# A change to a kernel

A Trainium2 kernel in Tile for eight cores. Each change is traced through the code before it is run; then its result is given, and at the end why.

## The inputs

From the reference program:

~~~python
kernel_name = 'mk_conv_attn_hybrid_d2_conv_nchw256_r2_5ba38e'
~~~

The reference program's inputs, by name, type and shape, before any split over the cores:

~~~text
x: bfloat16 [2, 128, 32, 32]
L0_conv_wq: bfloat16 [128, 128]
L0_conv_bq: bfloat16 [128]
L0_conv_wk: bfloat16 [128, 128]
L0_conv_bk: bfloat16 [128]
L0_conv_wv: bfloat16 [128, 128]
L0_conv_bv: bfloat16 [128]
L0_conv_gamma: bfloat16 [128]
L0_conv_beta: bfloat16 [128]
L1_attn_Wqkv: bfloat16 [128, 3072]
L1_attn_bqkv: bfloat16 [3072]
L1_attn_W0: bfloat16 [1024, 128]
L1_attn_b0: bfloat16 [128]
L1_ffn_Wr: bfloat16 [128, 8]
L1_ffn_br: bfloat16 [8]
L1_ffn_W1: bfloat16 [8, 128, 256]
L1_ffn_b1: bfloat16 [8, 256]
L1_ffn_W2: bfloat16 [8, 256, 128]
L1_ffn_b2: bfloat16 [8, 128]
L1_ffn_gamma: bfloat16 [128]
L1_ffn_beta: bfloat16 [128]
~~~

## The kernel

This version passes the check below.

~~~python
from contextlib import ExitStack
import numpy as np
import ml_dtypes
import concourse.bass as bass
from concourse import mybir
F32 = mybir.dt.float32
BF = mybir.dt.bfloat16
F16 = mybir.dt.float16
AX = mybir.AxisListType
ALU = mybir.AluOpType
ACT = mybir.ActivationFunctionType
GROUPS = [list(range(8))]
SCALE = 128 ** -0.5
NEG = -1.0e30
def input_shard_spec():
    return {"x": ("core_a", None, None, None)}
def conv_mask():
    m = np.arange(1024)[:, None]
    flat = np.arange(49)[None, :] * 1024 + m
    centre, tap = flat // 49, flat % 49
    y = centre // 32 + tap // 7 - 3
    x = centre % 32 + tap % 7 - 3
    ok = (y >= 0) & (y < 32) & (x >= 0) & (x < 32)
    mask = np.full((1024, 1024), NEG, np.float32)
    q = np.broadcast_to(m, flat.shape)
    mask[q[ok], (y * 32 + x)[ok]] = 0.0
    mask = mask.reshape(2, 4, 128, 1024).transpose(1, 2, 0, 3).reshape(4, 128, 2048)
    return mask.astype(ml_dtypes.bfloat16)
def spans(base, third):
    r0 = -(-(base - third) // 3)
    r1 = (base + 1023 - third) // 3
    return r0, r1 - r0 + 1, 3 * r0 + third - base
def pieces(r0, n):
    out, r = [], r0
    while r < r0 + n:
        m = min(r0 + n, (r // 512 + 1) * 512) - r
        out.append((r // 512 % 2, r // 1024 * 512 + r % 512, m, r - r0))
        r += m
    return out
def gather(tc, dst, src):
    gathers(tc, [(dst, src)])
def gathers(tc, pairs):
    with tc.collective(replica_groups=GROUPS, shared_outs=[d for d, _ in pairs], sems=len(pairs)) as cc:
        incs = [
            cc.remote_dma_broadcast_einops(d, s, remote_sem=sem, repeat="R p f -> S p R f")
            for (d, s), sem in zip(pairs, cc.sems)
        ]
        for (d, _), sem, inc in zip(pairs, cc.sems, incs):
            cc.wait_inc(sem, inc, acquire=[d])
def kernel(tc, ins, outs):
    nc = tc.nc
    ET = mybir.EngineType
    pid = nc.partition_id()
    qb = pid % 4
    img = pid // 4
    t_mask = nc.inline_tensor(conv_mask(), name="t_mask")
    tab_np = np.concatenate(
        [
            np.eye(128, dtype=np.float32),
            np.kron(np.eye(32), np.full((4, 4), 0.25)).astype(np.float32),
            np.eye(128).astype(ml_dtypes.bfloat16).view(np.float32),
            np.eye(128, dtype=np.float16).view(np.float32),
        ],
        axis=1,
    )
    t_tab = nc.inline_tensor(tab_np, name="t_tab")
    cls = np.zeros((3, 384), np.float16)
    cls[(1 + np.arange(384)) % 3, np.arange(384)] = 1
    t_cls = nc.inline_tensor(cls, name="t_cls")
    two = np.kron(np.eye(128, 2), np.ones((1, 256))).astype(ml_dtypes.bfloat16)
    t_two = nc.inline_tensor(two, name="t_two")
    with (
        tc.sbuf_pool(name="cst", bufs=1) as cst,
        tc.manual_schedule(engines={ET.PE, ET.DVE, ET.Activation, ET.Pool}),
        ExitStack() as rest,
        ExitStack() as banks,
    ):
        psm = rest.enter_context(tc.psum_pool(name="psm", bufs=2))
        pss = banks.enter_context(tc.psum_pool(name="pss", bufs=3))
        def big(name):
            return pss.tile([128, 1024], F32, name=name, tag="s")
        def bigh(name, dt):
            return pss.tile([128, 2048], dt, name=name, tag="s")
        def small(name, dt=F32):
            return psm.tile([128, 512 if dt is F32 else 1024], dt, name=name, tag="m")
        xt = cst.tile([128, 1024], BF, name="xt")
        xv = ins["x"][0].rearrange("c h w -> c (h w)")
        nc.sync.dma_start(out=xt[:, 0:512], in_=xv[:, 0:512])
        nc.scalar.dma_start(out=xt[:, 512:1024], in_=xv[:, 512:1024])
        wq = cst.tile([128, 128], BF, name="wq")
        wk = cst.tile([128, 128], BF, name="wk")
        wv = cst.tile([128, 128], BF, name="wv")
        nc.scalar.dma_start(out=wq[:], in_=ins["L0_conv_wq"][:, :])
        nc.scalar.dma_start(out=wk[:], in_=ins["L0_conv_wk"][:, :])
        tab = cst.tile([128, 384], F32, name="tab")
        nc.sync.dma_start(out=tab[:], in_=t_tab[:, :])
        id32 = tab[:, 0:128]
        grp_t = tab[:, 128:256]
        idbf = tab[:, 256:320].bitcast(BF)
        id16 = tab[:, 320:384].bitcast(F16)
        nc.scalar.dma_start(out=wv[:], in_=ins["L0_conv_wv"][:, :])
        nc.scalar.preload_act_table_set("natural_log_exp_and_others")
        mask = cst.tile([128, 2, 1024], BF, name="mask")
        nc.sync.dma_start(
            out=mask[:].rearrange("p t k -> p (t k)"),
            in_=t_mask[bass.ds(qb, 1), :, :].rearrange("o p f -> (o p) f"),
        )
        colv = cst.tile([128, 3], BF, name="colv")
        for i, nme in enumerate(("L0_conv_bq", "L0_conv_gamma", "L0_conv_beta")):
            nc.gpsimd.dma_start(out=colv[:, i : i + 1], in_=ins[nme][:].rearrange("(c o) -> c o", o=1))
        wqkv = cst.tile([128, 3, 128, 8], BF, name="wqkv")
        nc.sync.dma_start(out=wqkv[:].rearrange("c t d h -> c (t d h)"), in_=ins["L1_attn_Wqkv"][:, :])
        bqkv = cst.tile([128, 3, 8], BF, name="bqkv")
        nc.sync.dma_start(out=bqkv[:], in_=ins["L1_attn_bqkv"][:].rearrange("(t d h) -> d t h", t=3, h=8))
        w0 = cst.tile([128, 8, 128], BF, name="w0")
        nc.sync.dma_start(out=w0[:], in_=ins["L1_attn_W0"][:, :].rearrange("(d h) o -> d h o", h=8))
        b0b = cst.tile([128, 128], BF, name="b0b")
        nc.sync.dma_start(out=b0b[:], in_=ins["L1_attn_b0"][:].partition_broadcast(128))
        clsm = cst.tile([3, 384], F16, name="clsm")
        nc.sync.dma_start(out=clsm[:], in_=t_cls[:, :])
        w1 = cst.tile([128, 8, 256], BF, name="w1")
        nc.sync.dma_start(out=w1[:], in_=ins["L1_ffn_W1"][:, :, :].rearrange("e d f -> d e f"))
        w2 = cst.tile([128, 8, 2, 2, 128], BF, name="w2")
        nc.sync.dma_start(out=w2[:, :, :, 0, :], in_=ins["L1_ffn_W2"][:, :, :].rearrange("e (k f) d -> f e k d", k=2))
        b1r = cst.tile([128, 8, 128], BF, name="b1r")
        twot = cst.tile([128, 512], BF, name="twot")
        nc.sync.dma_start(out=twot[:], in_=t_two[:, :])
        b2 = cst.tile([1, 8, 128], BF, name="b2")
        nc.sync.dma_start(out=b2[:], in_=ins["L1_ffn_b2"][:, :].rearrange("(o e) d -> o e d", o=1))
        wr = cst.tile([128, 8], BF, name="wr")
        nc.sync.dma_start(out=wr[:], in_=ins["L1_ffn_Wr"][:, :])
        brb = cst.tile([128, 8], BF, name="brb")
        nc.sync.dma_start(out=brb[:], in_=ins["L1_ffn_br"][:].partition_broadcast(128))
        fcol = cst.tile([128, 2], BF, name="fcol")
        nc.sync.dma_start(out=fcol[:, 0:1], in_=ins["L1_ffn_gamma"][:].rearrange("(c o) -> c o", o=1))
        nc.sync.dma_start(out=fcol[:, 1:2], in_=ins["L1_ffn_beta"][:].rearrange("(c o) -> c o", o=1))
        zw = cst.tile([128, 512], BF, name="zw")
        nc.vector.memset(zw[:], 0.0)
        eps5 = cst.tile([128, 1], F32, name="eps5")
        nc.vector.memset(eps5[:], 1e-5)
        ones32 = cst.tile([128, 1], F32, name="ones32")
        nc.vector.memset(ones32[:], 1.0)
        yc0 = cst.tile([128, 2, 256], F16, name="yc0")
        yc = yc0[:, :, 0:128]
        r9 = cst.tile([128, 3, 9], F32, name="r9")
        nc.vector.memset(r9[:], -4.0)
        neg1 = cst.tile([1, 128], BF, name="neg1")
        nc.vector.memset(neg1[:], -1.0)
        ones128 = cst.tile([128, 128], BF, name="ones128")
        nc.vector.memset(ones128[:], 1.0)
        xqb = cst.tile([128, 256], BF, name="xqb")
        for t in range(2):
            nc.gpsimd.tensor_copy(xqb[:, t * 128 : t * 128 + 128], xt[:, bass.ds(qb * 128 + t * 512, 128)])
        ltm = cst.tile([128, 3, 2048], F16, name="ltm")
        ones16 = cst.tile([128, 1], F16, name="ones16")
        nc.vector.memset(ones16[:], 1.0)
        nc.gpsimd.memset(ltm[:].rearrange("c t m -> c (t m)").bitcast(F32), 0.0)
        nc.gpsimd.memset(b1r[:].rearrange("p a b -> p (a b)").bitcast(F32), 0.0)
        nc.gpsimd.memset(yc0[:].rearrange("p a b -> p (a b)").bitcast(F32), 0.0)
        nc.sync.dma_start(out=b1r[0:2, :, :], in_=ins["L1_ffn_b1"][:, :].rearrange("e (k f) -> k e f", k=2))
        wh = cst.tile([128, 3, 128], BF, name="wh")
        nc.gpsimd.tensor_copy(wh[:].unsqueeze(3), wqkv[:, :, :, bass.ds(pid, 1)])
        bh = cst.tile([128, 3], BF, name="bh")
        nc.gpsimd.tensor_copy(bh[:].unsqueeze(2), bqkv[:, :, bass.ds(pid, 1)])
        w0h = cst.tile([128, 128], BF, name="w0h")
        nc.gpsimd.tensor_copy(w0h[:].unsqueeze(1), w0[:, bass.ds(pid, 1), :])
        bh32 = cst.tile([128, 3], F32, name="bh32")
        nc.gpsimd.tensor_copy(bh32[:], bh[:])
        bhs = cst.tile([128, 3], F32, name="bhs")
        nc.gpsimd.tensor_scalar(bhs[:], bh[:], SCALE, None, ALU.mult)
        x1b = cst.tile([128, 2, 128], F32, name="x1b")
        mine = cst.tile([128, 256], F16, name="mine")
        lt = [cst.tile([128, 8, 128], F16, name=f"lt{t}") for t in range(2)]
        ltf = [lt[t][:].rearrange("c r f -> c (r f)") for t in range(2)]
        wv16 = cst.tile([128, 3, 128], F16, name="wv16")
        bw16 = cst.tile([3, 128], F16, name="bw16")
        s_t = [big("s0"), big("s1")]
        def warm(n, dst):
            for _ in range(n):
                nc.tensor.matmul(dst, lhsT=zw[:, 0:128], rhs=zw[:], start=True, stop=True)
        def fill(n, dst):
            for _ in range(n):
                nc.tensor.matmul(dst, lhsT=zw[:, 0:128], rhs=zw[:, 0:128], start=True, stop=True)
        warm(8, s_t[1][:, 0:512])
        gt_ps = small("gt_ps")
        nc.tensor.matmul(gt_ps[:, 0:128], lhsT=wq[:], rhs=wk[:], start=True, stop=True)
        nc.tensor.matmul(gt_ps[:, 128:129], lhsT=wk[:], rhs=colv[:, 0:1], start=True, stop=True)
        st = cst.tile([128, 2, 6], F32, name="st")
        nc.vector.bn_stats(st[:, 0, :], xt[:, 0:512])
        nc.vector.bn_stats(st[:, 1, :], xt[:, 512:1024])
        mv = cst.tile([128, 2], F32, name="mv")
        nc.vector.bn_aggr(mv[:], st[:].rearrange("p a b -> p (a b)"))
        nc.vector.scalar_tensor_tensor(mv[:, 1:2], mv[:, 0:1], mv[:, 0:1], mv[:, 1:2], ALU.mult, ALU.add)
        gs_ps = small("gs_ps")
        nc.tensor.matmul(gs_ps[:, 0:2], lhsT=grp_t, rhs=mv[:], start=True, stop=True)
        gv = cst.tile([128, 3], F32, name="gv")
        nc.vector.scalar_tensor_tensor(
            gv[:, 0:1], gs_ps[:, 0:1], gs_ps[:, 0:1], eps5[:], ALU.mult, ALU.subtract, reverse1=True
        )
        nc.vector.tensor_copy(gv[:, 2:3], gs_ps[:, 0:1])
        rs = cst.tile([128, 1], F32, name="rs")
        nc.scalar.activation(gv[:, 1:2], gs_ps[:, 1:2], ACT.Ln, bias=gv[:, 0:1])
        nc.scalar.activation(rs[:], gv[:, 1:2], ACT.Exp, scale=-0.5)
        def masked(t, hf):
            sl = slice(hf * 512, hf * 512 + 512)
            nc.tensor.matmul(s_t[t][:, sl], lhsT=idbf, rhs=mask[:, t, sl], start=True, stop=False)
        wvt_ps = bigh("wvt_ps", BF)
        nc.tensor.transpose(wvt_ps[:, 0:128], wv[:], idbf)
        wvr = cst.tile([128, 128], F16, name="wvr")
        bg = cst.tile([128, 2], F32, name="bg")
        nc.vector.tensor_copy(bg[:, 0:1], gt_ps[:, 128:129])
        xqn = cst.tile([128, 256], F32, name="xqn")
        nc.vector.tensor_scalar(xqn[:], xqb[:], gv[:, 2:3], None, ALU.subtract)
        gt32 = cst.tile([128, 128], F32, name="gt32")
        nc.scalar.mul(gt32[:], gt_ps[:, 0:128], rs[:])
        nc.scalar.mul(wvr[:], wvt_ps[:, 0:128], rs[:])
        nc.vector.tensor_tensor(bg[:, 1:2], bg[:, 0:1], rs[:], ALU.mult)
        warm(2, s_t[1][:, 0:512])
        masked(0, 0)
        masked(0, 1)
        g_ps = [small(f"g_ps{t}")[:, 0:128] for t in range(2)]
        for t in range(2):
            nc.tensor.matmul(g_ps[t], lhsT=gt32[:], rhs=xqn[:, t * 128 : t * 128 + 128], start=True, stop=True)
        g_hi = cst.tile([128, 2, 128], F16, name="g_hi")
        nc.vector.tensor_scalar(g_hi[:, 0, :], g_ps[0], bg[:, 0:1], rs[:], ALU.add, ALU.mult)
        nc.scalar.activation(g_hi[:, 1, :], g_ps[1], ACT.Identity, bias=bg[:, 1:2], scale=rs[:])
        def logits(g, t):
            for hf in range(2):
                sl = slice(hf * 512, hf * 512 + 512)
                nc.tensor.matmul(s_t[t][:, sl], lhsT=g[:, t, :], rhs=xt[:, sl], start=False, stop=True)
        v16 = cst.tile([128, 8, 128], F16, name="v16")
        v_ps = big("v_ps")
        for kt in range(8):
            nc.tensor.matmul(
                v_ps[:, kt * 128 : kt * 128 + 128], lhsT=xt[:, kt * 128 : kt * 128 + 128], rhs=wvr[:], start=True, stop=True
            )
        nc.scalar.copy(v16[:].rearrange("p a b -> p (a b)"), v_ps[:])
        logits(g_hi, 0)
        masked(1, 0)
        masked(1, 1)
        logits(g_hi, 1)
        p16 = cst.tile([128, 2, 1024], F16, name="p16")
        pt16 = cst.tile([128, 2, 1024], F16, name="pt16")
        sm = cst.tile([128, 2, 4], F32, name="sm")
        dg = cst.tile([128, 2, 128], F16, name="dg")
        pt_ps = [None, None]
        def vmax(t):
            nc.vector.tensor_reduce(sm[:, t, 0:1], s_t[t][:], axis=AX.X, op=ALU.max, negate=True)
        def pexp(t):
            nc.scalar.activation(p16[:, t, :], s_t[t][:], ACT.Exp, bias=sm[:, t, 0:1], accum_out=sm[:, t, 1:2])
        def pdiag(t):
            nc.vector.reciprocal(sm[:, t, 2:3], sm[:, t, 1:2])
            nc.vector.tensor_scalar(dg[:, t, :], id16, sm[:, t, 2:3], None, ALU.mult)
        def ptr(t):
            pt_ps[t] = [big(f"pt_ps{t}{h}") for h in range(2)]
            for kt in range(8):
                nc.tensor.matmul(
                    pt_ps[t][kt // 4][:, kt % 4 * 128 : kt % 4 * 128 + 128],
                    lhsT=p16[:, t, kt * 128 : kt * 128 + 128],
                    rhs=dg[:, t, :],
                    start=True,
                    stop=True,
                )
        def pt_evac(t):
            (nc.scalar.copy if t == 0 else nc.vector.tensor_copy)(pt16[:, t, 0:512], pt_ps[t][0][:, 0:512])
            nc.scalar.copy(pt16[:, t, 512:1024], pt_ps[t][1][:, 0:512])
        def pv(t):
            for kt in range(8):
                nc.tensor.matmul(
                    o_ps[t],
                    lhsT=v16[:, kt, :],
                    rhs=pt16[:, t, kt * 128 : kt * 128 + 128],
                    start=kt == 0,
                    stop=kt == 7,
                )
        vmax(0)
        vmax(1)
        warm(6, big("idle0")[:, 0:512])
        pexp(0)
        pexp(1)
        pdiag(0)
        ptr(0)
        pdiag(1)
        whT_ps = small("whT_ps", BF)
        for t in range(3):
            nc.tensor.transpose(whT_ps[:, t * 128 : t * 128 + 128], wh[:, t, :], idbf)
        whT = cst.tile([128, 3, 128], BF, name="whT")
        pt_evac(0)
        nc.scalar.copy(whT[:].rearrange("p a b -> p (a b)"), whT_ps[:, 0:384])
        ptr(1)
        pt_evac(1)
        o_ps = [small(f"o_ps{t}")[:, 0:128] for t in range(2)]
        pv(0)
        st6 = cst.tile([128, 2, 6], F32, name="st6")
        nc.vector.bn_stats(st6[:, 0, :], o_ps[0])
        pv(1)
        nc.vector.bn_stats(st6[:, 1, :], o_ps[1])
        st96 = cst.tile([128, 8, 12], F32, name="st96")
        gather(tc, st96[:], st6[:].rearrange("p a b -> p (a b)"))
        for e in (0, 4):
            nc.vector.tensor_scalar(w2[:, e : e + 4, :, 1, :], w2[:, e : e + 4, :, 0, :], -1.0, None, ALU.mult)
        gb32 = cst.tile([128, 2], F32, name="gb32")
        nc.vector.tensor_copy(gb32[:], fcol[:])
        br4 = cst.tile([128, 8], F32, name="br4")
        nc.vector.tensor_scalar(br4[:], brb[:], 0.25, None, ALU.mult)
        fc32 = cst.tile([128, 4], F32, name="fc32")
        nc.vector.tensor_copy(fc32[:, 0:2], colv[:, 1:3])
        x1 = cst.tile([128, 2, 128], F32, name="x1")
        xT_ps = [big(f"xT_ps{t}")[:, 0:128] for t in range(2)]
        for t in range(2):
            nc.tensor.matmul(xT_ps[t], lhsT=xqb[:, t * 128 : t * 128 + 128], rhs=idbf, start=True, stop=False)
        idle = big("idle")
        wv_ps = idle[:, 0:512]
        for t in range(3):
            nc.tensor.matmul(wv_ps[:, t * 128 : t * 128 + 128], lhsT=whT[:, t, :], rhs=w0h[:], start=True, stop=True)
        nc.tensor.matmul(wv_ps[0:3, 384:512], lhsT=bh[:], rhs=w0h[:], start=True, stop=True)
        warm(6, idle[:, 512:1024])
        bmv = cst.tile([128, 2], F32, name="bmv")
        nc.vector.bn_aggr(bmv[:], st96[:].rearrange("p a b -> p (a b)"))
        bq = cst.tile([128, 3], F32, name="bq")
        nc.scalar.activation(bq[:, 0:1], bmv[:, 1:2], ACT.Ln, bias=eps5[:])
        nc.scalar.activation(bq[:, 1:2], bq[:, 0:1], ACT.Exp, scale=-0.5)
        nc.vector.tensor_scalar(bq[:, 2:3], bmv[:, 0:1], fc32[:, 0:1], -1.0, ALU.mult, ALU.mult)
        ab = cst.tile([128, 2], F32, name="ab")
        nc.vector.scalar_tensor_tensor(ab[:, 1:2], bq[:, 2:3], bq[:, 1:2], fc32[:, 1:2], ALU.mult, ALU.add)
        nc.vector.tensor_scalar(ab[:, 0:1], bq[:, 1:2], fc32[:, 0:1], None, ALU.mult)
        nc.scalar.activation(x1[:, 0, :], o_ps[0], ACT.Relu, bias=ab[:, 1:2], scale=ab[:, 0:1])
        nc.vector.tensor_scalar(x1[:, 1, :], o_ps[1], ab[:, 0:1], ab[:, 1:2], ALU.mult, ALU.add)
        nc.vector.tensor_scalar(x1[:, 1, :], x1[:, 1, :], 0.0, None, ALU.max)
        nc.scalar.copy(bw16[:], wv_ps[0:3, 384:512])
        nc.scalar.copy(wv16[:].rearrange("p a b -> p (a b)"), wv_ps[:, 0:384])
        ls = cst.tile([128, 2, 6], F32, name="ls")
        lmv = cst.tile([128, 2, 2], F32, name="lmv")
        for t in range(2):
            nc.tensor.matmul(xT_ps[t], lhsT=x1[:, t, :], rhs=id32, start=False, stop=True)
        lr = cst.tile([128, 2, 2], F32, name="lr")
        lt16 = cst.tile([128, 2, 128], F16, name="lt16")
        dl = cst.tile([128, 2, 128], F16, name="dl")
        ltT_ps = [small(f"ltT_ps{t}")[:, 0:128] for t in range(2)]
        def lstats(t):
            nc.vector.bn_stats(ls[:, t, :], xT_ps[t])
            nc.vector.bn_aggr(lmv[:, t, :], ls[:, t, :])
            nc.scalar.activation(lr[:, 0, t : t + 1], lmv[:, t, 1:2], ACT.Ln, bias=eps5[:])
            nc.scalar.activation(lr[:, 1, t : t + 1], lr[:, 0, t : t + 1], ACT.Exp, scale=-0.5)
        def lcentre(t):
            nc.vector.tensor_scalar(lt16[:, t, :], xT_ps[t], lmv[:, t, 0:1], None, ALU.subtract)
        def ldiag(t):
            nc.vector.tensor_scalar(dl[:, t, :], id16, lr[:, 1, t : t + 1], None, ALU.mult)
            nc.tensor.matmul(ltT_ps[t], lhsT=lt16[:, t, :], rhs=dl[:, t, :], start=True, stop=True)
        fill(20, idle[:, 512:640])
        lstats(0)
        lcentre(0)
        lstats(1)
        ldiag(0)
        nc.scalar.copy(mine[:, 0:128], ltT_ps[0])
        lcentre(1)
        ldiag(1)
        nc.vector.tensor_copy(mine[:, 128:256], ltT_ps[1])
        bias_ps = small("bias_ps")
        for i in range(3):
            nc.tensor.matmul(
                bias_ps[:, i * 128 : i * 128 + 128], lhsT=clsm[:, i * 128 : i * 128 + 128], rhs=bw16[:], start=True, stop=True
            )
        bias_t = cst.tile([128, 6, 128], F16, name="bias_t")
        nc.scalar.copy(bias_t[:, 0:3, :].rearrange("p a b -> p (a b)"), bias_ps[:, 0:384])
        nc.gpsimd.tensor_copy(bias_t[:, 3:6, :], bias_t[:, 0:3, :])
        warm(3, idle[:, 512:1024])
        gathers(tc, [(lt[t][:], mine[:, t * 128 : t * 128 + 128]) for t in range(2)])
        for t in range(2):
            nc.vector.tensor_tensor(x1b[:, t, :], xT_ps[t], b0b[:], ALU.add)
        x1T_ps = big("x1T_ps")
        for t in range(2):
            nc.tensor.transpose(x1T_ps[:, t * 128 : t * 128 + 128], x1b[:, t, :], id32)
        x1bT = cst.tile([128, 256], F32, name="x1bT")
        x1bTb = cst.tile([128, 256], F32, name="x1bTb")
        nc.vector.tensor_copy(x1bT[:], x1T_ps[:, 0:256])
        nc.gpsimd.tensor_scalar(x1bTb[:], x1bT[:], gb32[:, 1:2], None, ALU.add)
        sw_ps = big("sw_ps")
        nc.tensor.matmul(sw_ps[:, 0:8], lhsT=ones128[:], rhs=wr[:], start=True, stop=True)
        swr = cst.tile([128, 8], F32, name="swr")
        nc.vector.tensor_copy(swr[:], sw_ps[:, 0:8])
        send = [cst.tile([128, 8, 128], BF, name=f"send{i}") for i in range(2)]
        recv = [cst.tile([128, 8, 128], BF, name=f"recv{i}") for i in range(2)]
        q16 = cst.tile([128, 2, 1024], F16, name="q16")
        k16 = cst.tile([128, 2, 1024], F16, name="k16")
        u16 = cst.tile([128, 4, 4, 128], BF, name="u16")
        md = cst.tile([128, 8, 128], F16, name="md")
        nm = cst.tile([128, 16], F32, name="nm")
        den = cst.tile([128, 16], F32, name="den")
        at = cst.tile([128, 16, 3], F32, name="at")
        dj = cst.tile([128, 128], F16, name="dj")
        pe16 = [cst.tile([128, 1024], F16, name=f"pe16_{i}") for i in range(4)]
        def q_evac(b, t, ps):
            r0, n, n0 = spans(1024 * b, t)
            nc.scalar.activation(q16[:, b, n0 : n0 + 3 * n - 2 : 3], ps[:, 0:n], ACT.Identity, bias=bh32[:, t : t + 1])
        def k_evac(b, t, ps):
            r0, n, n0 = spans(2048 + 1024 * b, t)
            nc.vector.tensor_scalar(
                k16[:, b, n0 : n0 + 3 * n - 2 : 3], ps[:, 0:n], bh32[:, t : t + 1], SCALE, ALU.add, ALU.mult
            )
        def ka_evac(b, t, ps):
            r0, n, n0 = spans(2048 + 1024 * b, t)
            nc.scalar.activation(
                k16[:, b, n0 : n0 + 3 * n - 2 : 3], ps[:, 0:n], ACT.Identity, bias=bhs[:, t : t + 1], scale=SCALE
            )
        def proj(base, t, ps):
            r0, n, n0 = spans(base, t)
            for h, o, m, d in pieces(r0, n):
                nc.tensor.matmul(ps[:, d : d + m], lhsT=wh[:, t, :], rhs=ltf[h][:, o : o + m], start=True, stop=True)
        for t in range(3):
            m0 = (t - 1) % 3
            n = len(range(m0, 2048, 3))
            r0 = 1365 + (1 + m0) // 3
            for h, o, m, d in pieces(r0, n):
                a = m0 + 3 * d
                nc.gpsimd.tensor_copy(ltm[:, t, a : a + 3 * m - 2 : 3], ltf[h][:, o : o + m])
        tiles = [(half, b, b * 8 + 4 * half + i) for half in range(2) for b in range(2) for i in range(4)]
        sc = [None] * 16
        u_ps = [None] * 4
        def score(k):
            _, b, tl = tiles[k]
            lo = (tl - b * 8) * 128
            sc[k] = big(f"sc{k}")
            for hf in range(2):
                sl = slice(hf * 512, hf * 512 + 512)
                nc.tensor.matmul(sc[k][:, sl], lhsT=k16[:, b, lo : lo + 128], rhs=q16[:, b, sl], start=True, stop=True)
        def value(k):
            g, i = k // 4, k % 4
            tl = tiles[k][2]
            if i == 0:
                u_ps[g] = small(f"u_ps{g}")
            dst = u_ps[g][:, i * 128 : i * 128 + 128]
            for t in range(3):
                nc.tensor.matmul(dst, lhsT=ltm[:, t, tl * 128 : tl * 128 + 128], rhs=wv16[:, t, :], start=t == 0, stop=t == 2)
        def vmax2(k):
            nc.vector.tensor_reduce(nm[:, k : k + 1], sc[k][:], axis=AX.X, op=ALU.max, negate=True)
        def exp2(k):
            nc.scalar.activation(pe16[k % 4][:], sc[k][:], ACT.Exp, bias=nm[:, k : k + 1], accum_out=den[:, k : k + 1])
        def own(k):
            _, b, tl = tiles[k]
            lo = (tl - b * 8) * 128
            return pe16[k % 4][:, lo : lo + 128]
        e_ps = [None] * 4
        def pick(k):
            g, i = k // 4, k % 4
            nc.gpsimd.tensor_tensor(md[:, k % 8, :], own(k), id16, ALU.mult)
        def picked(g):
            e_ps[g] = small(f"e_ps{g}")
            for i in range(4):
                nc.tensor.matmul(e_ps[g][:, i : i + 1], lhsT=md[:, (4 * g + i) % 8, :], rhs=ones16[:], start=True, stop=True)
        def u_evac(g):
            c0 = tiles[4 * g][2] % 3
            if g == 3:
                nc.vector.tensor_tensor(
                    u16[:, g, :, :], u_ps[g][:].rearrange("p (a b) -> p a b", a=4), bias_t[:, c0 : c0 + 4, :], ALU.add
                )
                return
            nc.scalar.copy(u16[:, g, :, :].rearrange("p a b -> p (a b)"), u_ps[g][:])
            nc.gpsimd.tensor_tensor(u16[:, g, :, :], u16[:, g, :, :], bias_t[:, c0 : c0 + 4, :], ALU.add)
        def weigh0(g):
            nc.vector.reciprocal(at[:, 4 * g : 4 * g + 4, 0], den[:, 4 * g : 4 * g + 4])
        def weigh(g):
            half, b, g0 = g // 2, g % 2, g * 4
            nc.vector.tensor_tensor(at[:, g0 : g0 + 4, 1], e_ps[g][:, 0:4], at[:, g0 : g0 + 4, 0], ALU.mult)
            nc.gpsimd.tensor_tensor(
                send[half][:, b * 4 : b * 4 + 4, :],
                u16[:, g, :, :],
                at[:, g0 : g0 + 4, 1:2].to_broadcast([128, 4, 128]),
                ALU.mult,
            )
        def weigh_last(k):
            nc.vector.scalar_tensor_tensor(dj[:], own(k), 1.0, id16, ALU.mult, ALU.mult, accum_out=at[:, k, 1:2])
        def inverse(k0, k1):
            nc.vector.reciprocal(at[:, k0:k1, 0], den[:, k0:k1])
        def deliver(k):
            eng = nc.gpsimd if k < 14 else nc.vector
            eng.tensor_scalar(
                send[1][:, k - 8, :], u16[:, 3, k - 12, :], at[:, k, 0:1], at[:, k, 1:2], ALU.mult, ALU.mult
            )
        def exchange(half):
            with tc.collective(replica_groups=GROUPS, shared_outs=[recv[half][:]], sems=1) as cc:
                inc = cc.remote_dma_broadcast_einops(
                    recv[half][:], send[half][:], remote_sem=cc.sems[0], rearrange="R p S f -> S p R f"
                )
                cc.wait_inc(cc.sems[0], inc, acquire=[recv[half][:]])
        kk = [big(f"kk{i}") for i in range(3)]
        kp = {}
        qp = {}
        for half, key in enumerate(("k00", "k01", "k02", "k11", "q02", "q01")):
            (qp if key[0] == "q" else kp)[key[1:]] = kk[half // 2][:, half % 2 * 512 : half % 2 * 512 + 512]
        def kproj(b, t):
            if f"{b}{t}" not in kp:
                kp[f"{b}{t}"] = small(f"kp{b}{t}")
            proj(2048 + 1024 * b, t, kp[f"{b}{t}"])
        def qproj(b, t):
            if f"{b}{t}" not in qp:
                qp[f"{b}{t}"] = small(f"qp{b}{t}")
            proj(1024 * b, t, qp[f"{b}{t}"])
        def qe(b, t):
            q_evac(b, t, qp[f"{b}{t}"])
        def ke(b, t, to=k_evac):
            to(b, t, kp[f"{b}{t}"])
        qproj(0, 0)
        kproj(1, 0)
        qproj(0, 1)
        qproj(0, 2)
        kproj(1, 1)
        qe(0, 0)
        qe(0, 1)
        ke(1, 0)
        qe(0, 2)
        for t in range(3):
            kproj(0, t)
        ke(0, 0)
        ke(0, 1)
        ke(0, 2, ka_evac)
        ke(1, 1)
        qproj(1, 0)
        qproj(1, 1)
        score(0)
        qe(1, 0)
        qe(1, 1)
        qproj(1, 2)
        kproj(1, 2)
        score(1)
        qe(1, 2)
        ke(1, 2, ka_evac)
        score(2)
        after = {2: (0, 1), 3: (2, 3), 5: (4, 5), 6: (6, 7), 8: (8, 9), 9: (10, 11), 11: (12, 13), 12: (14, 15)}
        for k in range(16):
            if k == 15:
                weigh_last(12)
            vmax2(k)
            exp2(k)
            if k < 12:
                pick(k)
            if k in (5, 9, 13):
                picked(k // 4 - 1)
            for j in after.get(k, ()):
                value(j)
            if k + 3 < 16:
                score(k + 3)
            if k in (4, 7, 10):
                u_evac(k // 3 - 1)
            if k in (5, 9, 13):
                weigh0(k // 4 - 1)
            if k in (7, 11, 15):
                weigh(k // 4 - 1)
            if k == 11:
                exchange(0)
            if k == 13:
                warm(5, big("idle2")[:, 0:512])
        t2s = [small(f"t2s{t}") for t in range(2)]
        t2_ps = [t2s[t][:, 0:128] for t in range(2)]
        for t in range(2):
            nc.tensor.matmul(t2_ps[t], lhsT=id32, rhs=x1b[:, t, :], start=True, stop=False)
        inverse(12, 15)
        u_evac(3)
        deliver(12)
        weigh_last(13)
        deliver(13)
        weigh_last(14)
        inverse(15, 16)
        weigh_last(15)
        deliver(14)
        deliver(15)
        exchange(1)
        banks.close()
        t2T = cst.tile([128, 256], BF, name="t2T")
        t2Tb = cst.tile([128, 256], F32, name="t2Tb")
        dr = cst.tile([128, 2, 128], F16, name="dr")
        rb = cst.tile([128, 2, 128], BF, name="rb")
        pc = cst.tile([128, 2, 8], BF, name="pc")
        lr3 = cst.tile([128, 2], F32, name="lr3")
        ls3 = cst.tile([128, 2, 6], F32, name="ls3")
        lm3 = cst.tile([128, 2, 2], F32, name="lm3")
        ln3 = cst.tile([128, 2], F32, name="ln3")
        xxT = cst.tile([128, 256], F16, name="xxT")
        dmy = cst.tile([1, 1], F32, name="dmy")
        p3 = banks.enter_context(tc.psum_pool(name="p3", bufs=1, reuse_waits="tile"))
        def bank(name, tag, bufs):
            return p3.tile([128, 512], F32, name=name, tag=tag, bufs=bufs)
        h_ps = [None] * 8
        def bias1(e):
            if h_ps[e] is None:
                h_ps[e] = bank(f"h_ps{e}", "h", 4)
            nc.tensor.matmul(h_ps[e][:], lhsT=b1r[:, e, :], rhs=twot[:], start=True, stop=False)
        t2T_ps = bank("t2T_ps", "y", 1)
        xxT_ps = bank("xxT_ps", "x", 1)
        def resid(t):
            for r in range(8):
                nc.tensor.matmul(t2_ps[t], lhsT=idbf, rhs=recv[t][:, r, :], start=False, stop=r == 7)
        def resid_t(t):
            sl = slice(t * 128, t * 128 + 128)
            for r in range(8):
                nc.tensor.matmul(t2T_ps[:, sl], lhsT=recv[t][:, r, :], rhs=idbf, start=r == 0, stop=r == 7)
        def norm(t):
            sl = slice(t * 128, t * 128 + 128)
            nc.vector.bn_stats(ls3[:, t, :], t2_ps[t])
            nc.vector.bn_aggr(lm3[:, t, :], ls3[:, t, :])
            nc.scalar.activation(ln3[:, t : t + 1], lm3[:, t, 1:2], ACT.Ln, bias=eps5[:])
            nc.scalar.activation(lr3[:, t : t + 1], ln3[:, t : t + 1], ACT.Exp, scale=-0.5)
            nc.vector.tensor_scalar(yc[:, t, :], t2_ps[t], lm3[:, t, 0:1], None, ALU.subtract)
            nc.vector.tensor_tensor(t2T[:, sl], t2T_ps[:, sl], x1bT[:, sl], ALU.add)
            nc.scalar.activation(rb[:, t, :], ln3[:, t : t + 1].to_broadcast([128, 128]), ACT.Exp, scale=-0.5)
        def scaled(t):
            nc.vector.tensor_scalar(dr[:, t, :], id16, lr3[:, t : t + 1], None, ALU.mult)
        def logit(t):
            sl = slice(t * 128, t * 128 + 128)
            nc.tensor.matmul(t2s[0][:, 128 + 8 * t : 136 + 8 * t], lhsT=t2T[:, sl], rhs=wr[:], start=True, stop=True)
            nc.vector.scalar_tensor_tensor(
                pc[:, t, :], swr[:], lm3[:, t, 0:1], t2s[0][:, 128 + 8 * t : 136 + 8 * t], ALU.mult, ALU.subtract
            )
        def xpose(t):
            sl = slice(t * 128, t * 128 + 128)
            nc.tensor.matmul(xxT_ps[:, sl], lhsT=yc[:, t, :], rhs=dr[:, t, :], start=True, stop=True)
            nc.vector.tensor_copy(xxT[:, sl], xxT_ps[:, sl])
        resid(0)
        resid_t(0)
        norm(0)
        scaled(0)
        h_ps[2] = bank("h_ps2", "h", 4)
        warm(4, h_ps[2][:])
        bias1(0)
        resid(1)
        resid_t(1)
        norm(1)
        nc.scalar.activation(dmy[:], ones32[0:1, :], ACT.Gelu)
        logit(0)
        xpose(0)
        bias1(1)
        scaled(1)
        logit(1)
        bias1(2)
        xpose(1)
        fill(2, t2s[1][:, 256:384])
        for t in range(2):
            nc.tensor.matmul(t2s[0][:, 160:168], lhsT=rb[:, t, :], rhs=pc[:, t, :], start=t == 0, stop=t == 1)
        bias1(3)
        pl = cst.tile([128, 8], F32, name="pl")
        nc.vector.scalar_tensor_tensor(pl[:], t2s[0][:, 160:168], -1.0 / 1024, br4[:], ALU.mult, ALU.add)
        fill(4, t2s[1][:, 256:384])
        pls = cst.tile([128, 8, 8], F32, name="pls")
        gather(tc, pls[:], pl[:])
        hh = cst.tile([128, 8, 2, 256], BF, name="hh")
        def expert(e):
            if e >= 4:
                bias1(e)
            for k in range(2):
                nc.tensor.matmul(
                    h_ps[e][:, k * 256 : k * 256 + 256],
                    lhsT=w1[:, e, k * 128 : k * 128 + 128],
                    rhs=xxT[:],
                    start=False,
                    stop=k == 1,
                )
            nc.scalar.activation(hh[:, e, :, :].rearrange("p a b -> p (a b)"), h_ps[e][:], ACT.Gelu)
        lg = cst.tile([128, 2, 8], F32, name="lg")
        rt = cst.tile([128, 16], F32, name="rt")
        th = cst.tile([128, 4, 16], F32, name="th")
        for e in range(6):
            expert(e)
            if e == 1:
                nc.vector.tensor_reduce(lg[:], pls[:].rearrange("p (i r) e -> p i e r", i=2), axis=AX.X, op=ALU.add)
                nc.vector.tensor_reduce(rt[:, 0:2], lg[:], axis=AX.X, op=ALU.max)
                nc.vector.tensor_tensor(lg[:], lg[:], rt[:, 0:2].unsqueeze(2).to_broadcast([128, 2, 8]), ALU.subtract)
                nc.scalar.activation(th[:, 0, :], lg[:].rearrange("p a b -> p (a b)"), ACT.Tanh, scale=0.5)
        nc.vector.tensor_scalar(th[:, 1, :], th[:, 0, :], -1.0, 1.0, ALU.mult, ALU.add)
        rc = r9[:, 0:2, :]
        nc.vector.reciprocal(rc[:, :, 0:8], th[:, 1, :].rearrange("p (a b) -> p a b", a=2))
        nc.vector.tensor_reduce(rt[:, 2:4], rc, axis=AX.X, op=ALU.add)
        nc.vector.reciprocal(rt[:, 4:6], rt[:, 2:4])
        ex = cst.tile([128, 2, 8], F32, name="ex")
        nc.vector.scalar_tensor_tensor(
            ex[:], rc[:, :, 0:8], 0.5, rt[:, 4:6].unsqueeze(2).to_broadcast([128, 2, 8]), ALU.subtract, ALU.mult
        )
        ld = cst.tile([128, 2, 8], F32, name="ld")
        nc.vector.tensor_tensor(ld[:, 0, :], ex[:, 0, :], ex[:, 1, :], ALU.add)
        nc.vector.reciprocal(ld[:, 1, :], ld[:, 0, :])
        vt = cst.tile([128, 16], F32, name="vt")
        vd = cst.tile([128, 8], F32, name="vd")
        idx = cst.tile([128, 8], mybir.dt.uint32, name="idx")
        nc.vector.scalar_tensor_tensor(
            vt[:, 0:8].unsqueeze(1), ld[:, 1:2, :], 1024.0 / 320.0, ex[:, bass.ds(img, 1), :], ALU.min, ALU.mult
        )
        nc.vector.max(vt[:, 8:16], vt[:, 0:8])
        nc.vector.max_index(idx[:], vt[:, 8:16], vt[:, 0:8])
        nc.vector.tensor_scalar(vd[:], vt[:, 8:16], vt[:, 8:9], None, ALU.subtract)
        expert(6)
        nc.scalar.activation(th[:, 3, 0:8], vd[:], ACT.Tanh, scale=0.5 * 320.0 / 1024.0)
        expert(7)
        sd_ps = [bank(f"sd_ps{t}", "h", 4) for t in range(2)]
        s_ps = [sd_ps[t][:, 0:128] for t in range(2)]
        d_ps = [sd_ps[t][:, 128:256] for t in range(2)]
        for t in range(2):
            nc.tensor.matmul(sd_ps[t][:, 0:256], lhsT=dr[:, t, :], rhs=yc0[:, t, :], start=True, stop=False)
        why = "an index of max_index over 8 values"
        _, top = nc.values_load_multi_w_load_instructions(
            idx[0:1, 0:2], engines=(ET.PE,), min_val=0, max_val=7, skip_runtime_bounds_check_because=why
        )
        e0, e1 = (bass.ds(v, 1) for v in top)
        nc.vector.tensor_tensor(t2Tb[:], t2T_ps[:, 0:256], x1bTb[:], ALU.add)
        e2 = cst.tile([128, 4, 8], F32, name="e2")
        nc.vector.tensor_scalar(e2[:, 0, :], th[:, 3, 0:8], -1.0, 1.0, ALU.mult, ALU.add)
        nc.vector.reciprocal(r9[:, 2, 0:8], e2[:, 0, :])
        nc.vector.tensor_reduce(rt[:, 7:8], r9[:, 2, :], axis=AX.X, op=ALU.add)
        nc.vector.tensor_scalar(e2[:, 1, 0:1], r9[:, 2, 0:1], r9[:, 2, 1:2], 0.5, ALU.subtract, ALU.mult)
        nc.vector.reciprocal(rt[:, 8:9], rt[:, 7:8])
        nc.scalar.activation(e2[:, 2, 0:1], e2[:, 1, 0:1], ACT.Tanh, scale=rt[:, 8:9])
        lso = cst.tile([128, 2, 6], F32, name="lso")
        lmo = cst.tile([128, 2, 2], F32, name="lmo")
        lno = cst.tile([128, 2], F32, name="lno")
        lro = cst.tile([128, 2], F32, name="lro")
        z = cst.tile([128, 2, 128], F16, name="z")
        dz = cst.tile([128, 2, 128], F16, name="dz")
        fin = cst.tile([128, 256], BF, name="fin")
        zs = cst.tile([128, 2, 128], F32, name="zs")
        ss = cst.tile([128, 2, 128], F32, name="ss")
        def biases(t):
            for dst, sign, e in ((d_ps[t], neg1[:], e1), (s_ps[t], ones128[0:1, :], e1), (d_ps[t], ones128[0:1, :], e0)):
                nc.tensor.matmul(dst, lhsT=sign, rhs=b2[:, e, :].rearrange("p o f -> p (o f)"), start=False, stop=False)
        def experts(t):
            sl = slice(t * 128, t * 128 + 128)
            for k in range(2):
                nc.tensor.matmul(
                    d_ps[t],
                    lhsT=hh[:, e0, k, sl].rearrange("p o f -> p (o f)"),
                    rhs=w2[:, e0, k, 0, :].rearrange("p o f -> p (o f)"),
                    start=False,
                    stop=False,
                )
            for k in range(2):
                nc.tensor.matmul(
                    sd_ps[t][:, 0:256],
                    lhsT=hh[:, e1, k, sl].rearrange("p o f -> p (o f)"),
                    rhs=w2[:, e1, k, :, :].rearrange("p o s f -> p (o s f)"),
                    start=False,
                    stop=k == 1,
                )
        def settle(t):
            (nc.scalar.copy if t else nc.vector.tensor_copy)(ss[:, t, :], s_ps[t])
        def mix(t):
            nc.vector.scalar_tensor_tensor(zs[:, t, :], d_ps[t], e2[:, 3, 0:1], ss[:, t, :], ALU.mult, ALU.add)
        def moments(t):
            nc.vector.bn_stats(lso[:, t, :], zs[:, t, :])
        def rstd(t):
            nc.vector.bn_aggr(lmo[:, t, :], lso[:, t, :])
            nc.scalar.activation(lno[:, t : t + 1], lmo[:, t, 1:2], ACT.Ln, bias=eps5[:])
            nc.scalar.activation(lro[:, t : t + 1], lno[:, t : t + 1], ACT.Exp, scale=-0.5)
        def centre(t):
            nc.gpsimd.tensor_scalar(z[:, t, :], zs[:, t, :], lmo[:, t, 0:1], None, ALU.subtract)
        def spread(t):
            nc.vector.tensor_scalar(dz[:, t, :], id16, lro[:, t : t + 1], None, ALU.mult)
        def finish(t):
            sl = slice(t * 128, t * 128 + 128)
            zT = small(f"zT{t}")[:, 0:128]
            nc.tensor.matmul(zT, lhsT=z[:, t, :], rhs=dz[:, t, :], start=True, stop=True)
            nc.vector.scalar_tensor_tensor(fin[:, sl], zT, gb32[:, 0:1], t2Tb[:, sl], ALU.mult, ALU.add)
        nc.scalar.preload_act_table_set("natural_log_exp_and_others")
        biases(0)
        biases(1)
        experts(0)
        nc.vector.tensor_scalar(e2[:, 3, 0:1], e2[:, 2, 0:1], 0.5, 0.5, ALU.mult, ALU.add)
        settle(0)
        experts(1)
        mix(0)
        settle(1)
        moments(0)
        rstd(0)
        centre(0)
        mix(1)
        moments(1)
        spread(0)
        rstd(1)
        centre(1)
        finish(0)
        spread(1)
        finish(1)
        fall = [cst.tile([128, 8, 128], BF, name=f"fall{t}") for t in range(2)]
        gathers(tc, [(fall[t][:], fin[:, t * 128 : t * 128 + 128]) for t in range(2)])
        for t in range(2):
            for b in range(2):
                nc.sync.dma_start(
                    out=outs[0][b].rearrange("c h w -> c (h w)")[:, t * 512 : t * 512 + 512],
                    in_=fall[t][:, 4 * b : 4 * b + 4, :].rearrange("c r f -> c (r f)"),
                )
~~~

## The check

Each version is built for the chip and then run in the instruction-level simulator with its race detector on. The run must end, and the outputs must be finite and agree with the reference within bounds. A version can fail by a data race, a semaphore race, a deadlock, NaN or inf, wrong values, a read of memory that it has not written, or a refusal by the build. The simulator fills memory that was never written with NaN and refuses most reads of bytes that still belong to an earlier tile. Tile gives a tile its slot at its first write; tiles of one tag take their slots in the order in which the code first writes them, while other ready work may be reordered; a deadlock over slots is found when the kernel is built.

## Change 1, to the kernel above

~~~diff
--- before.py
+++ after.py
@@ -64,7 +64,7 @@
         axis=1,
     )
     t_tab = nc.inline_tensor(tab_np, name="t_tab")
-    cls = np.zeros((3, 384), np.float16)
+    cls = np.zeros((128, 384), np.float16)
     cls[(1 + np.arange(384)) % 3, np.arange(384)] = 1
     t_cls = nc.inline_tensor(cls, name="t_cls")
     two = np.kron(np.eye(128, 2), np.ones((1, 256))).astype(ml_dtypes.bfloat16)
@@ -116,7 +116,7 @@
         nc.sync.dma_start(out=w0[:], in_=ins["L1_attn_W0"][:, :].rearrange("(d h) o -> d h o", h=8))
         b0b = cst.tile([128, 128], BF, name="b0b")
         nc.sync.dma_start(out=b0b[:], in_=ins["L1_attn_b0"][:].partition_broadcast(128))
-        clsm = cst.tile([3, 384], F16, name="clsm")
+        clsm = cst.tile([128, 384], F16, name="clsm")
         nc.sync.dma_start(out=clsm[:], in_=t_cls[:, :])
         w1 = cst.tile([128, 8, 256], BF, name="w1")
         nc.sync.dma_start(out=w1[:], in_=ins["L1_ffn_W1"][:, :, :].rearrange("e d f -> d e f"))
@@ -173,7 +173,8 @@
         lt = [cst.tile([128, 8, 128], F16, name=f"lt{t}") for t in range(2)]
         ltf = [lt[t][:].rearrange("c r f -> c (r f)") for t in range(2)]
         wv16 = cst.tile([128, 3, 128], F16, name="wv16")
-        bw16 = cst.tile([3, 128], F16, name="bw16")
+        bw16 = cst.tile([128, 128], F16, name="bw16")
+        nc.gpsimd.memset(bw16[:].bitcast(F32), 0.0)
         s_t = [big("s0"), big("s1")]
         def warm(n, dst):
             for _ in range(n):
@@ -327,7 +328,7 @@
         nc.scalar.activation(x1[:, 0, :], o_ps[0], ACT.Relu, bias=ab[:, 1:2], scale=ab[:, 0:1])
         nc.vector.tensor_scalar(x1[:, 1, :], o_ps[1], ab[:, 0:1], ab[:, 1:2], ALU.mult, ALU.add)
         nc.vector.tensor_scalar(x1[:, 1, :], x1[:, 1, :], 0.0, None, ALU.max)
-        nc.scalar.copy(bw16[:], wv_ps[0:3, 384:512])
+        nc.scalar.copy(bw16[0:3, :], wv_ps[0:3, 384:512])
         nc.scalar.copy(wv16[:].rearrange("p a b -> p (a b)"), wv_ps[:, 0:384])
         ls = cst.tile([128, 2, 6], F32, name="ls")
         lmv = cst.tile([128, 2, 2], F32, name="lmv")
@@ -356,16 +357,8 @@
         lcentre(1)
         ldiag(1)
         nc.vector.tensor_copy(mine[:, 128:256], ltT_ps[1])
-        bias_ps = small("bias_ps")
-        for i in range(3):
-            nc.tensor.matmul(
-                bias_ps[:, i * 128 : i * 128 + 128], lhsT=clsm[:, i * 128 : i * 128 + 128], rhs=bw16[:], start=True, stop=True
-            )
-        bias_t = cst.tile([128, 6, 128], F16, name="bias_t")
-        nc.scalar.copy(bias_t[:, 0:3, :].rearrange("p a b -> p (a b)"), bias_ps[:, 0:384])
-        nc.gpsimd.tensor_copy(bias_t[:, 3:6, :], bias_t[:, 0:3, :])
+        gathers(tc, [(lt[t][:], mine[:, t * 128 : t * 128 + 128]) for t in range(2)])
         warm(3, idle[:, 512:1024])
-        gathers(tc, [(lt[t][:], mine[:, t * 128 : t * 128 + 128]) for t in range(2)])
         for t in range(2):
             nc.vector.tensor_tensor(x1b[:, t, :], xT_ps[t], b0b[:], ALU.add)
         x1T_ps = big("x1T_ps")
@@ -383,12 +376,12 @@
         recv = [cst.tile([128, 8, 128], BF, name=f"recv{i}") for i in range(2)]
         q16 = cst.tile([128, 2, 1024], F16, name="q16")
         k16 = cst.tile([128, 2, 1024], F16, name="k16")
-        u16 = cst.tile([128, 4, 4, 128], BF, name="u16")
+        u16 = cst.tile([128, 3, 4, 128], BF, name="u16")
         md = cst.tile([128, 8, 128], F16, name="md")
         nm = cst.tile([128, 16], F32, name="nm")
         den = cst.tile([128, 16], F32, name="den")
         at = cst.tile([128, 16, 3], F32, name="at")
-        dj = cst.tile([128, 128], F16, name="dj")
+        dj = cst.tile([128, 2, 128], F16, name="dj")
         pe16 = [cst.tile([128, 1024], F16, name=f"pe16_{i}") for i in range(4)]
         def q_evac(b, t, ps):
             r0, n, n0 = spans(1024 * b, t)
@@ -430,8 +423,9 @@
             if i == 0:
                 u_ps[g] = small(f"u_ps{g}")
             dst = u_ps[g][:, i * 128 : i * 128 + 128]
+            nc.tensor.matmul(dst, lhsT=clsm[:, tl % 3 * 128 : tl % 3 * 128 + 128], rhs=bw16[:], start=True, stop=False)
             for t in range(3):
-                nc.tensor.matmul(dst, lhsT=ltm[:, t, tl * 128 : tl * 128 + 128], rhs=wv16[:, t, :], start=t == 0, stop=t == 2)
+                nc.tensor.matmul(dst, lhsT=ltm[:, t, tl * 128 : tl * 128 + 128], rhs=wv16[:, t, :], start=False, stop=t == 2)
         def vmax2(k):
             nc.vector.tensor_reduce(nm[:, k : k + 1], sc[k][:], axis=AX.X, op=ALU.max, negate=True)
         def exp2(k):
@@ -444,19 +438,12 @@
         def pick(k):
             g, i = k // 4, k % 4
             nc.gpsimd.tensor_tensor(md[:, k % 8, :], own(k), id16, ALU.mult)
-        def picked(g):
+        def picked(g, n=4):
             e_ps[g] = small(f"e_ps{g}")
-            for i in range(4):
+            for i in range(n):
                 nc.tensor.matmul(e_ps[g][:, i : i + 1], lhsT=md[:, (4 * g + i) % 8, :], rhs=ones16[:], start=True, stop=True)
         def u_evac(g):
-            c0 = tiles[4 * g][2] % 3
-            if g == 3:
-                nc.vector.tensor_tensor(
-                    u16[:, g, :, :], u_ps[g][:].rearrange("p (a b) -> p a b", a=4), bias_t[:, c0 : c0 + 4, :], ALU.add
-                )
-                return
             nc.scalar.copy(u16[:, g, :, :].rearrange("p a b -> p (a b)"), u_ps[g][:])
-            nc.gpsimd.tensor_tensor(u16[:, g, :, :], u16[:, g, :, :], bias_t[:, c0 : c0 + 4, :], ALU.add)
         def weigh0(g):
             nc.vector.reciprocal(at[:, 4 * g : 4 * g + 4, 0], den[:, 4 * g : 4 * g + 4])
         def weigh(g):
@@ -469,14 +456,15 @@
                 ALU.mult,
             )
         def weigh_last(k):
-            nc.vector.scalar_tensor_tensor(dj[:], own(k), 1.0, id16, ALU.mult, ALU.mult, accum_out=at[:, k, 1:2])
+            nc.vector.scalar_tensor_tensor(dj[:, k - 14, :], own(k), 1.0, id16, ALU.mult, ALU.mult, accum_out=at[:, k, 1:2])
         def inverse(k0, k1):
             nc.vector.reciprocal(at[:, k0:k1, 0], den[:, k0:k1])
         def deliver(k):
-            eng = nc.gpsimd if k < 14 else nc.vector
-            eng.tensor_scalar(
-                send[1][:, k - 8, :], u16[:, 3, k - 12, :], at[:, k, 0:1], at[:, k, 1:2], ALU.mult, ALU.mult
-            )
+            src = u_ps[3][:, (k - 12) * 128 : (k - 11) * 128]
+            if k < 14:
+                nc.vector.tensor_scalar(send[1][:, k - 8, :], src, at[:, k, 1:2], None, ALU.mult)
+            else:
+                nc.vector.tensor_scalar(send[1][:, k - 8, :], src, at[:, k, 0:1], at[:, k, 1:2], ALU.mult, ALU.mult)
         def exchange(half):
             with tc.collective(replica_groups=GROUPS, shared_outs=[recv[half][:]], sems=1) as cc:
                 inc = cc.remote_dma_broadcast_einops(
@@ -528,11 +516,9 @@
         score(2)
         after = {2: (0, 1), 3: (2, 3), 5: (4, 5), 6: (6, 7), 8: (8, 9), 9: (10, 11), 11: (12, 13), 12: (14, 15)}
         for k in range(16):
-            if k == 15:
-                weigh_last(12)
             vmax2(k)
             exp2(k)
-            if k < 12:
+            if k < 14:
                 pick(k)
             if k in (5, 9, 13):
                 picked(k // 4 - 1)
@@ -554,15 +540,15 @@
         t2_ps = [t2s[t][:, 0:128] for t in range(2)]
         for t in range(2):
             nc.tensor.matmul(t2_ps[t], lhsT=id32, rhs=x1b[:, t, :], start=True, stop=False)
+        picked(3, 2)
         inverse(12, 15)
-        u_evac(3)
+        weigh_last(14)
+        nc.vector.tensor_tensor(at[:, 12:14, 1], e_ps[3][:, 0:2], at[:, 12:14, 0], ALU.mult)
         deliver(12)
-        weigh_last(13)
         deliver(13)
-        weigh_last(14)
+        deliver(14)
         inverse(15, 16)
         weigh_last(15)
-        deliver(14)
         deliver(15)
         exchange(1)
         banks.close()
@@ -602,7 +588,7 @@
             nc.scalar.activation(lr3[:, t : t + 1], ln3[:, t : t + 1], ACT.Exp, scale=-0.5)
             nc.vector.tensor_scalar(yc[:, t, :], t2_ps[t], lm3[:, t, 0:1], None, ALU.subtract)
             nc.vector.tensor_tensor(t2T[:, sl], t2T_ps[:, sl], x1bT[:, sl], ALU.add)
-            nc.scalar.activation(rb[:, t, :], ln3[:, t : t + 1].to_broadcast([128, 128]), ACT.Exp, scale=-0.5)
+            nc.gpsimd.tensor_copy(rb[:, t, :], lr3[:, t : t + 1].to_broadcast([128, 128]))
         def scaled(t):
             nc.vector.tensor_scalar(dr[:, t, :], id16, lr3[:, t : t + 1], None, ALU.mult)
         def logit(t):
@@ -614,31 +600,34 @@
         def xpose(t):
             sl = slice(t * 128, t * 128 + 128)
             nc.tensor.matmul(xxT_ps[:, sl], lhsT=yc[:, t, :], rhs=dr[:, t, :], start=True, stop=True)
+        def xevac(t):
+            sl = slice(t * 128, t * 128 + 128)
             nc.vector.tensor_copy(xxT[:, sl], xxT_ps[:, sl])
         resid(0)
         resid_t(0)
         norm(0)
         scaled(0)
         h_ps[2] = bank("h_ps2", "h", 4)
-        warm(4, h_ps[2][:])
+        warm(3, h_ps[2][:])
+        logit(0)
+        xpose(0)
+        xevac(0)
         bias1(0)
         resid(1)
         resid_t(1)
         norm(1)
         nc.scalar.activation(dmy[:], ones32[0:1, :], ACT.Gelu)
-        logit(0)
-        xpose(0)
         bias1(1)
         scaled(1)
         logit(1)
         bias1(2)
         xpose(1)
-        fill(2, t2s[1][:, 256:384])
         for t in range(2):
             nc.tensor.matmul(t2s[0][:, 160:168], lhsT=rb[:, t, :], rhs=pc[:, t, :], start=t == 0, stop=t == 1)
         bias1(3)
         pl = cst.tile([128, 8], F32, name="pl")
         nc.vector.scalar_tensor_tensor(pl[:], t2s[0][:, 160:168], -1.0 / 1024, br4[:], ALU.mult, ALU.add)
+        xevac(1)
         fill(4, t2s[1][:, 256:384])
         pls = cst.tile([128, 8, 8], F32, name="pls")
         gather(tc, pls[:], pl[:])
@@ -748,7 +737,7 @@
             nc.scalar.activation(lno[:, t : t + 1], lmo[:, t, 1:2], ACT.Ln, bias=eps5[:])
             nc.scalar.activation(lro[:, t : t + 1], lno[:, t : t + 1], ACT.Exp, scale=-0.5)
         def centre(t):
-            nc.gpsimd.tensor_scalar(z[:, t, :], zs[:, t, :], lmo[:, t, 0:1], None, ALU.subtract)
+            (nc.vector if t else nc.gpsimd).tensor_scalar(z[:, t, :], zs[:, t, :], lmo[:, t, 0:1], None, ALU.subtract)
         def spread(t):
             nc.vector.tensor_scalar(dz[:, t, :], id16, lro[:, t : t + 1], None, ALU.mult)
         def finish(t):
~~~

### Trace

1. The hunks in diff order.
 - `cls`, `clsm`: 3 partitions become 128; rows 3 to 127 are zero.
 - `bw16`: [128,128], with a new Pool memset through an F32 bitcast; the scalar copy now writes rows 0:3.
 - `bias_ps` (tag "m" of `psm`), `bias_t` and their evacuations go; `gathers` moves above `warm(3, ...)`.
 - `u16` has 3 groups; `dj` has 2 slots.
 - `value`: a leading matmul of `clsm` by `bw16` with start=True; the three `ltm` matmuls use start=False.
 - `picked(g, n=4)`; `u_evac` loses its bias add and the g == 3 branch.
 - `weigh_last` indexes `dj` by k - 14; `deliver` reads `u_ps[3]` directly on DVE.
 - Loop: `weigh_last(12)` goes; `pick` runs for k < 14.
 - Tail: `picked(3, 2)` is added after the `t2_ps` matmuls; `u_evac(3)` and `weigh_last(13)` go; a DVE product of `e_ps[3]` and `at` comes in.
 - `rb` is a Pool copy; `xpose` is split from `xevac`; `logit(0)` and `xpose(0)` move earlier; warm/fill counts change; `centre(1)` goes to DVE.

2. Class table. `cls[(1 + np.arange(384)) % 3, ...]` fills rows 0 to 2 only. The DMA moves [128,384] into [128,384]. For `bw16`, the memset covers all 128 rows as [128,64] F32, and the copy then writes rows 0:3 from `wv_ps[0:3, 384:512]`. Both are tracked writes to one tile, memset first. The matmul contracts 128 rows, of which 125 are 0 times 0. No unwritten byte is read.

3. Bias choice. Before, tile i of group g used `bias_t[c0 + i]`, with c0 = `tiles[4g][2] % 3` and block j equal to block j mod 3. Now it is `tl % 3`. Group 3 has tl 12 to 15: old blocks 0,1,2,3 (3 being 0), new 0,1,2,0. Group 1 has tl 8 to 11: c0 = 2, old 2,3,4,5, new 2,0,1,2. They agree.

4. PSUM flags in `value`. Does the start=True of tile i+1 damage tile i? The Trainium skill's PSUM page says that a first matmul clears the bits of the whole bank, not the data. Each tile's four matmuls finish issuing before the next tile's first, so no open group is cut. The sum is intact.

5. `md` and `dj`. Picks 12 and 13 write md slots 4 and 5, last read by `picked(1)` at k = 9, long before. `picked(3, 2)` reads (12+0)%8 = 4 and 5. `weigh_last` is now called for 14 and 15 only, so `dj` slots are 0 and 1. `pe16[2]` and `pe16[3]` still hold k = 14 and 15.

6. Operands in the tail. `deliver` reads PSUM on DVE, one PSUM tensor input, with SBUF scalars; legal. `at[:, 12:14, 1]` is e times the reciprocal, so one scalar suffices for k < 14. `u_ps[3]` is now live until `deliver(15)`, where before `u_evac(3)` freed it. That lengthened life asks for a slot count.

7. Tag "m", `psm`, bufs=2. First writes from the score loop on: u0 (k=2), e0 (k=5), u1 (k=5), u2 (k=8), e1 (k=9), u3 (k=11), e2 (k=13), then t2s0, t2s1, then the new e3, later zT0, zT1. Call the slots A and B.
 - First trips: u0 in A, e0 in B. u_evac(0) at k=4 frees A, so u1 takes A. e0 is read by `weigh(0)` at k=7, u1 by u_evac(1) at k=7.
 - Middle: u2 at k=8 and e1 at k=9 take the two; u2 is freed at k=10, so u3 takes that slot, say A, at k=11. e1 is freed by `weigh(1)` at k=11, so e2 takes B at k=13.
 - End: `weigh(2)` at k=15 frees B, so t2s0 takes B. t2s1 needs A, held by u3.

8. Before the change, t2s1 waited for `u_evac(3)`, a DVE read that needed only `u_ps[3]` and `bias_t`; A came free and nothing PE did later was required. What does A need now? Its last reader is `deliver(15)`, on DVE behind `deliver(12)`. `deliver(12)` reads `at[:, 12, 1:2]`, which `nc.vector.tensor_tensor(at[:, 12:14, 1], e_ps[3][:, 0:2], ...)` writes. That reads `e_ps[3]`, first written by `picked(3, 2)`.

9. Can `picked(3, 2)` run first? Its line stands after the loop `nc.tensor.matmul(t2_ps[t], lhsT=id32, ...)`, PE is in `manual_schedule`, and tiles of a tag get first writes in code order. So e3 follows t2s1 on PE. The circle is: t2s1 matmul waits for u3's release; the release waits for `deliver(15)`; that waits for e3; e3 comes behind t2s1.

10. Would another slot assignment break the circle? Even if u3 were out of the way, e3 is the third tile after t2s0 and t2s1 in two slots. t2s0 is read last by `pl`, and t2s1 is read by `norm(1)` and filled by `fill(4, t2s[1]...)`. All of these follow `exchange(1)`, which sends `send[1]`, written by `deliver`, which needs e3. So neither could be released for e3. The removal of `bias_ps` took away one earlier allocation of the tag and added no slot; `bufs=2` is unchanged.

11. Remaining places. `logit(0)` and `xpose(0)` come after `norm(0)` and `scaled(0)`, so `t2T`, `lm3` and `dr` are written. `logit(0)`'s start clears bits in t2s0's bank, where `resid(0)` has already ended. `rb` from `lr3` is the same quantity, exp(-0.5 ln). `xevac(1)` precedes the experts. The swap of `gathers` with `warm` moves no PSUM allocation. These close.

12. Forecast: the slot cycle among u3, t2s0, t2s1 and e3 depends on no timing, comes up on every schedule, and should be reported when slots are allocated in the build, before any value is computed. No other fault was found to compete with it. The expected result is a deadlock.

Verdict before the run: it deadlocks (chance of passing: 3 in 100).

### Result

The version deadlocked.

~~~text
concourse.bass_interp.DeadlockException: Deadlock detected!
Tile t2s1_701 (needed by I-703, InstMatmult from kernel.py::542) is waiting for a slot of tag 'm' of pool 'psm' (bufs=2); all of that tag's slots are held by t2s0_700, u_ps3_647.
If the tiles on a line above must be live at the same time, raise bufs= for their tag or give some of them another tag.
Core 0, ins I-705, InstMatmult from kernel.py::444 deadlocked waiting for instruction I-703, InstMatmult from kernel.py::542 to start in instruction I-705
Core 0, ins I-706, InstMatmult from kernel.py::444 deadlocked waiting for instruction I-703, InstMatmult from kernel.py::542 to start in instruction I-706
Core 0, ins I-706, InstMatmult from kernel.py::444 deadlocked waiting for instruction I-705, InstMatmult from kernel.py::444 to start in instruction I-706
Core 0, ins I-709, InstTensorTensor from kernel.py::546 deadlocked waiting for instruction I-706, InstMatmult from kernel.py::444 to complete in instruction I-709
Core 0, ins I-709, InstTensorTensor from kernel.py::546 deadlocked waiting for instruction I-705, InstMatmult from kernel.py::444 to complete in instruction I-709
Core 0, ins I-709, InstTensorTensor from kernel.py::546 deadlocked waiting for instruction I-703, InstMatmult from kernel.py::542 to start in instruction I-709
Core 0, ins I-710, InstTensorScalarPtr from kernel.py::465 deadlocked waiting for instruction I-709, InstTensorTensor from kernel.py::546 to complete in instruction I-710
Core 0, ins I-711, InstTensorScalarPtr from kernel.py::465 deadlocked waiting for instruction I-709, InstTensorTensor from kernel.py::546 to complete in instruction I-711
Core 0, ins I-711, InstTensorScalarPtr from kernel.py::465 deadlocked waiting for instruction I-710, InstTensorScalarPtr from kernel.py::465 to start in instruction I-711
Core 0, ins I-712, InstTensorScalarPtr from kernel.py::467 deadlocked waiting for inst
~~~

## Trying a fix

Steps 8 and 9 found this: t2s1_701, for I-703, waits while t2s0_700 and u_ps3_647 hold tag 'm'; I-705 and I-706 of `picked(3, 2)` queue behind it, stopping I-709 and deliveries I-710, I-711. The message is cut at I-712. The repair issues `picked(3, 2)` before `t2s`.

~~~diff
--- before.py
+++ after.py
@@ -537,9 +537,9 @@
             if k == 13:
                 warm(5, big("idle2")[:, 0:512])
+        picked(3, 2)
         t2s = [small(f"t2s{t}") for t in range(2)]
         t2_ps = [t2s[t][:, 0:128] for t in range(2)]
         for t in range(2):
             nc.tensor.matmul(t2_ps[t], lhsT=id32, rhs=x1b[:, t, :], start=True, stop=False)
-        picked(3, 2)
         inverse(12, 15)
         weigh_last(14)
~~~

The tile e3 takes the slot that `weigh(2)` frees, beside u3. The DVE product at `at[:, 12:14, 1]` then frees e3 for t2s0, and `deliver(15)` frees u3 for t2s1; neither needs a later PE instruction. The count stays at two slots and no space is added. The remaining risk is a numerical or build fault hidden in the other hunks, since the deadlock stopped the run; none shows in the code. Chance of passing: 90 in 100.

The patched version passed the check.

The pass confirms that, once `e_ps[3]` comes first, two slots of tag "m" suffice, and that no second fault met by the check lay behind the deadlock; the patched version was not run on a chip. The patch cures the fault and keeps the whole change. It gives up an overlap: `t2s0` now waits for the product that reads `e_ps[3]`. No hunk was tested alone.

## Why change 1 failed

Two facts decide it: a tag has `bufs` slots, as the message shows, and its tiles get their first writes in code order, as the check states. A tile whose slot waits for a release must not stand ahead of another tile of that tag on which the release depends.

Before the change, `u_evac(3)` added the bias to `u_ps[3]` on DVE, wrote the sum to `u16` and freed the slot with no PE work after `t2s` required.

On a chip. The build stops while the instructions are being ordered, so no program exists and nothing reaches a chip.

The trace in hindsight. Steps 8 and 9 decided it. The last link, `deliver(15)`, is read from the code, since the printed waits end at `deliver(14)`.

Step 10 holds as well: in the code order as changed, with `u_ps[3]` out of tag "m", `t2s0` and `t2s1` would hold both slots, and both are read after `exchange(1)`, which needs `e_ps[3]`. Moving `u_ps[3]` alone would therefore not have cured it. Reordering alone did: the patched version leaves `u_ps[3]` in tag "m" and passes.

Step 7's slot letters are a hand assignment; the message confirms the final holders. The build stop tested none of the value doubts closed in steps 2 to 5; the patched version passed the check with those lines in it.

To carry over. When a change moves a tile's last use later, for instance by reading it directly instead of a copy, recount its tag's slots to the new last use, and check whether that use depends, directly or through other work, on another tile of the same tag whose first write is coded after the allocation waiting for the slot.
